# A change to a kernel

A Trainium2 kernel in Tile. Each change is traced through the code before it is run; then its result is given, and at the end why.

## The inputs

From the reference program:

~~~python
kernel_name = 'mk_decoder_preln_d1_seqx_r4_9d57a5'
~~~

The reference program's inputs, by name, type and shape:

~~~text
x: float32 [8, 256, 1024]
ctx_4096: float32 [8, 256, 1024]
L0_attn_Win: float32 [128, 1024]
L0_attn_bin: float32 [128]
L0_attn_ln1_w: float32 [4, 128]
L0_attn_ln1_b: float32 [4, 128]
L0_attn_phz_re: float32 [4, 128]
L0_attn_phz_im: float32 [4, 128]
L0_attn_lc_re: float32 [4, 128]
L0_attn_lc_im: float32 [4, 128]
L0_attn_sc_lin: float32 [4, 128]
L0_attn_ln2_w: float32 [4, 128]
L0_attn_ln2_b: float32 [4, 128]
L0_attn_W1: float32 [4, 512, 128]
L0_attn_b1: float32 [4, 512]
L0_attn_W2: float32 [4, 128, 512]
L0_attn_b2: float32 [4, 128]
L0_attn_lnl_w: float32 [128]
L0_attn_lnl_b: float32 [128]
L0_attn_Wout: float32 [1024, 128]
L0_attn_bout: float32 [1024]
L0_xattn_conv_w: float32 [1, 2, 7]
L0_xattn_bn_gamma: float32 [1]
L0_xattn_bn_beta: float32 [1]
L0_ffn_gate_w: float32 [1024, 8]
L0_ffn_expert_w: float32 [8, 1024, 1024]
~~~

## The kernel

This version passes the check below. Parts that the changes do not touch are left out, as marked.

~~~python
import itertools
from contextlib import ExitStack
import concourse.bass as bass
import concourse.tile as tile
from concourse import mybir
from concourse.masks import make_identity
from concourse._compat import with_exitstack
F32 = mybir.dt.float32
U8 = mybir.dt.uint8
I32 = mybir.dt.int32
AF = mybir.ActivationFunctionType
ALU = mybir.AluOpType
AX = mybir.AxisListType
P = 128
B, S, D = 8, 256, 1024
NT = B * S // P
DEPTH, DIM, DFF = 4, 128, 512
NK = D // P
NCH = 4
CT = 512
E = 8
EPS = 1e-5
TOPC = 154
DROP = S - TOPC
TILES = 4
MORE = B * S // P - TILES
LISTED = 26
ALWAYS = 4
BRANCHES = 8
FAR = 1 << 20
SENT = -3.4028234663852886e38
TINY = 1e-30
TAPS = 7
PARTS = 4
GH = B * NK // PARTS
TRIALS = 5
SHARE = -0.2563
REACH = 0.6
SLOPE = 84.0
_COLS = {}
_at = 0
for _name, _n in (
    ("bin", 1), ("ln1_w", DEPTH), ("ln1_b", DEPTH), ("phz_re", DEPTH), ("phz_im", DEPTH),
    ("lc_re", DEPTH), ("lc_im", DEPTH), ("sc_lin", DEPTH), ("ln2_w", DEPTH), ("ln2_b", DEPTH),
    ("b1", DEPTH * 4), ("b2", DEPTH), ("lnl_w", 1), ("lnl_b", 1),
    ("conv_w", 2 * TAPS), ("bn_gamma", 1), ("bn_beta", 1),
):
    _COLS[_name] = (_at, _n)
    _at += _n
NVEC = _at
@with_exitstack
def decoder_kernel(ctx: ExitStack, tc: tile.TileContext, x_t, x_rows, ctx_t, vecs, win_t, w1_t, w2_t, wout_t,
                   bout, gate_w, expert_w, out):
    nc = tc.nc
    const = ctx.enter_context(tc.tile_pool(name="const", bufs=1))
    until_routed = ctx.enter_context(ExitStack())
    xpool = until_routed.enter_context(tc.tile_pool(name="x", bufs=1, side="right"))
    maskp = ctx.enter_context(tc.tile_pool(name="mask", bufs=1))
    statp = ctx.enter_context(tc.tile_pool(name="stats", bufs=1))
    until_gates = ctx.enter_context(ExitStack())
    psum = until_gates.enter_context(tc.tile_pool(name="psum", bufs=2, space=bass.MemoryType.PSUM))
    tp_bufs, mm_bufs, st_bufs = 2, 3, 2
    def ps_tp():
        return psum.tile([P, CT], F32, tag="tp", name="ps_tp", bufs=tp_bufs)
    def ps_mm():
        return psum.tile([P, CT], F32, tag="mm", name="ps_mm", bufs=mm_bufs)
    def ps_st():
        return psum.tile([P, CT], F32, tag="st", name="ps_st", bufs=st_bufs)
    psum_cols = until_gates.enter_context(tc.tile_pool(name="psum_cols", bufs=1, space=bass.MemoryType.PSUM))
    shared = psum_cols.tile([P, 16, 32], F32, name="ps_cols")
    places = itertools.cycle(range(16))
    def ps_cols():
        return shared[:, next(places), :]
    ident = const.tile([P, P], F32, name="ident")
    make_identity(nc, ident)
    ones = const.tile([P, P], F32, name="ones")
    nc.gpsimd.memset(ones, 1.0)
    mean_x = const.tile([P, P], F32, name="mean_x")
    nc.gpsimd.memset(mean_x, 1.0 / D)
    mean_w = const.tile([P, 1], F32, name="mean_w")
    nc.gpsimd.memset(mean_w, 1.0 / DIM)
    root = const.tile([P, NT // NCH], F32, name="minus_half")
    nc.gpsimd.memset(root, -0.5)
    center = const.tile([P, P], F32, name="center")
    nc.vector.tensor_scalar(center, ident, 1.0 / DIM, None, ALU.subtract)
    eps_t = const.tile([P, 1], F32, name="eps_t")
    nc.gpsimd.memset(eps_t, EPS)
    upper = const.tile([P, P], F32, name="upper")
    nc.gpsimd.memset(upper, 1.0)
    nc.gpsimd.affine_select(out=upper, in_=upper, pattern=[[1, P]], compare_op=ALU.is_gt, fill=0.0,
                            base=0, channel_multiplier=-1)
    def numbered(name, pattern, n, base=0, step=1, pool=const):
        i = pool.tile([P, n], I32, name=f"{name}_i")
        nc.gpsimd.iota(i, pattern=pattern, base=base, channel_multiplier=step)
        f = pool.tile([P, n], F32, name=name)
        nc.gpsimd.tensor_copy(f, i)
        return f
    token = numbered("token", [[P, NT]], NT)
    ebase = numbered("ebase", [[TILES * P, E]], E, step=0)
    ejump = numbered("ejump", [[(MORE - TILES) * P, E]], E, base=(E - 1) * TILES * P, step=0)
    dram = ctx.enter_context(tc.tile_pool(name="dram", bufs=1, space=bass.MemoryType.DRAM))
    SLOTS = E * (TILES + MORE) * P
    meta = dram.tile([SLOTS + P, 2], F32, name="meta")
    normed_rows = dram.tile([B * S + P, D], F32, name="normed_rows")
    vec = const.tile([P, NVEC], F32, name="vec")
    nc.scalar.dma_start(out=vec, in_=vecs)
    gw = const.tile([P, NK, E], F32, name="gw")
    nc.scalar.dma_start(out=gw, in_=gate_w)
    bo = const.tile([P, NK], F32, name="bo")
    nc.scalar.dma_start(out=bo, in_=bout)
    def col(name, i=0):
        at, n = _COLS[name]
        return vec[:, at + i : at + i + 1]
    def cols(name):
        at, n = _COLS[name]
        return vec[:, at : at + n]
    xs = [xpool.tile([P, NK, CT], F32, tag=f"x{c}", name=f"x{c}") for c in range(NCH)]
    mean_of = const.tile([P, NT], F32, name="mean_of")
    inv_std = const.tile([P, NT], F32, name="inv_std")
    def over_features(rs):
        rb = ps_st()
        for q in range(4):
            nc.tensor.transpose(rb[:, q * P : (q + 1) * P], rs[:, q : q + 1].to_broadcast([P, P]), ident)
        return rb
    def after(ins, others, reason):
        for o in others:
            tc.add_manual_dep(ins, o.name, mybir.DependencyInfo(
                mybir.DependencyClass.Sync, mybir.DependencyReason.DATA), reason=reason)
    with ExitStack() as early:
        tkp = early.enter_context(tc.tile_pool(name="topk", bufs=1))
        v = nc.vector
        fails = tkp.tile([P, PARTS], F32, name="fails", bufs=1)
        place = tkp.tile([P, 8], F32, name="place", bufs=1)
        for r in range(8):
            nc.gpsimd.memset(place[:, r : r + 1], float(r + 1))
        power = tkp.tile([P, GH], F32, name="power", bufs=1)
        nc.gpsimd.memset(power, 0.5)
        def signs(n):
            return float(S - 2 * n)
        def load_ctx(hb):
            ctx_h = tkp.tile([P, GH, S], F32, tag="ctx", name="ctx", bufs=2)
            for q in range(GH // 4):
                b, g = divmod(hb * (GH // 4) + q, 2)
                nc.sync.dma_start(out=ctx_h[:, 4 * q : 4 * q + 4, :].rearrange("p j c -> p (j c)"),
                                  in_=ctx_t[b, g])
            return ctx_h
        ctxs = []
        def search(hb):
            ctx_h = ctxs[hb] if hb < len(ctxs) else load_ctx(hb)
            def small(name, n=1, dt=F32):
                shape = [P, GH] if n == 1 else [P, GH, n]
                return tkp.tile(shape, dt, tag=f"tk_{name}", name=f"tk_{name}", bufs=2)
            def pair(name, dt=F32):
                return tkp.tile([P, 2, GH], dt, tag=f"tk_{name}", name=f"tk_{name}", bufs=2)
            st = small("st", 6)
            for i in range(GH):
                v.bn_stats(st[:, i, :], ctx_h[:, i, :])
            sd = small("sd")
            v.tensor_scalar(sd, st[:, :, 2], 2.0 / S, TINY, ALU.mult, ALU.add)
            nc.gpsimd.tensor_tensor(sd, sd, power, ALU.pow)
            trial = pair("trial")
            ends = tkp.tile([P, 2, 2, GH], F32, tag="tk_ends", name="tk_ends", bufs=2)
            v.scalar_tensor_tensor(trial[:, 0], sd, -SHARE, st[:, :, 1], ALU.mult, ALU.subtract)
            v.scalar_tensor_tensor(ends[:, 0, 0], sd, REACH, trial[:, 0], ALU.mult, ALU.add)
            v.scalar_tensor_tensor(ends[:, 0, 1], sd, -REACH, trial[:, 0], ALU.mult, ALU.add)
# ... lines 166 to 168 left out
            for n in range(TRIALS - 1):
                for i in range(GH):
                    junk = tkp.tile([P, S], F32, tag="tkj", name="tkj")
# ... lines 172 to 175 left out
                v.tensor_scalar(is_high, trial[:, 1], signs(DROP), None, ALU.is_le)
                for side, which in enumerate((is_low, is_high)):
                    v.copy_predicated(ends[:, :, side], which.unsqueeze(1).to_broadcast([P, 2, GH]),
                                      trial)
                aim = DROP + (3.5 if n == TRIALS - 2 else 2.5)
                wide, r, w = pair("wide"), small("r"), small("w")
                v.tensor_tensor(wide, ends[:, :, 1], ends[:, :, 0], ALU.subtract)
# ... lines 183 to 190 left out
            for i in range(GH):
                hid = tkp.tile([P, S], F32, tag="hid", name="hid")
# ... lines 193 to 214 left out
            for i in range(GH):
                b, j = divmod(hb * GH + i, NK)
                v.tensor_scalar(mask[:, b, j, :], ctx_h[:, i, :], t[:, i : i + 1], None, ALU.is_ge)
            yield
        waiting = [search(hb) for hb in range(PARTS)]
# ... lines 220 to 234 left out
        smax = statp.tile([P, 2, B, NK], F32, name="smax")
        ssum = statp.tile([P, 2, B, NK], F32, name="ssum")
        def kept_and_dropped(c):
            for u in range(2):
                b = 2 * c + u
                for k in range(NK):
                    src = xs[c][:, k, u * S : (u + 1) * S]
                    comb = statp.tile([P, 2, S], F32, tag="comb", name="comb", bufs=3)
                    for st, (x0, x1, op) in enumerate(((src, mask[:, b, k, :], ALU.mult),
                                                       (src, comb[:, 0, :], ALU.subtract))):
                        nc.vector.tensor_tensor_reduce(comb[:, st, :], x0, x1, 1.0, SENT, op, ALU.max,
                                                       accum_out=smax[:, st, b, k : k + 1])
# ... lines 247 to 249 left out
        def normed_x1(c):
            rb = over_features(inv_std[:, 4 * c : 4 * c + 4])
            for g in range(2):
                o = slice(4 * g, 4 * g + 4)
                nc.vector.tensor_tensor(xs[c][:, o, :], xs[c][:, o, :],
                                        rb.unsqueeze(1).to_broadcast([P, 4, CT]), ALU.mult)
        with ExitStack() as dec:
            wp = dec.enter_context(tc.tile_pool(name="wdec", bufs=1))
            w1 = wp.tile([P, DEPTH, DFF], F32, name="w1")
            w2 = wp.tile([P, DEPTH, DFF // P, DIM], F32, name="w2")
            win = wp.tile([P, NK, DIM], F32, tag="w_io", name="win")
            b1 = wp.tile([P, DEPTH * 4], F32, name="b1f")
            b2 = wp.tile([P, DEPTH], F32, name="b2f")
            turned_w = wp.tile([P, DEPTH, DIM], F32, name="turned_w")
            h = [wp.tile([P, CT], F32, tag=f"h{c}", name=f"h{c}") for c in range(NCH)]
            turn = wp.tile([P, DEPTH, 2, S], F32, name="turn")
            decay = wp.tile([P, DEPTH], F32, name="decay")
            init_a = wp.tile([P, DEPTH], F32, name="init_a")
            init_b = wp.tile([P, DEPTH], F32, name="init_b")
            lp = dec.enter_context(tc.tile_pool(name="lay", bufs=2))
            def line_tile(name):
                return lp.tile([P, CT], F32, tag="y", name=name, bufs=4)
            def columns_std(cols, out_):
                ve = lp.tile([P, 4], F32, tag="ve", name="ve", bufs=4)
                nc.vector.tensor_scalar(ve, cols[:, 0:4], EPS, None, ALU.add)
                nc.gpsimd.tensor_tensor(out_, ve, root, ALU.pow)
            def wide_inverse_std(src, out_):
                acc = None
                for g in range(NK // 2):
                    sq = lp.tile([P, 2, CT], F32, tag="sq", name="sq")
                    nc.scalar.activation(sq, src[:, 2 * g : 2 * g + 2, :], AF.Square)
                    if acc is not None:
                        nc.gpsimd.tensor_tensor(sq, sq, acc, ALU.add)
# ... lines 283 to 290 left out
            def load_x(c):
                for g in range(2):
                    o = slice(4 * g, 4 * g + 4)
                    nc.sync.dma_start(out=xs[c][:, o, :], in_=x_t[c, :, o, :])
            rows = []
            def load_rows(c):
                r = maskp.tile([P, CT // P, D], F32, tag="mask", name="rows")
                nc.sync.dma_start(out=r, in_=x_rows[c])
                mv = lp.tile([P, 4, 2], F32, tag="mv", name="mv")
                for q in range(4):
                    st = lp.tile([P, 2, 6], F32, tag="bn", name="bn", bufs=2)
# ... lines 302 to 305 left out
                ve = lp.tile([P, 4], F32, tag="ve", name="ve", bufs=4)
                nc.vector.tensor_scalar(ve, mv[:, :, 1], EPS, None, ALU.add)
                rs = lp.tile([P, 4], F32, tag="rs0", name="rs0", bufs=4)
                nc.gpsimd.tensor_tensor(rs, ve, root, ALU.pow)
                rows.append(rs)
            load_rows(0)
            load_x(0)
# ... lines 313 to 322 left out
            mask = maskp.tile([P, B, NK, S], U8, tag="mask", name="mask")
            v = nc.vector
            def small(name):
                return wp.tile([P, DEPTH], F32, tag=f"tab_{name}", name=name)
            powers = []
            def phases(some):
# ... lines 329 to 332 left out
                for m, (pc, ps) in enumerate(powers):
                    n = 1 << m
                    lo, hi = slice(0, n), slice(n, 2 * n)
                    tmp = lp.tile([P, 2, 2, S], F32, tag="mi", name="tab_tmp")
# ... lines 337 to 410 left out
            off = wp.tile([P, NK], F32, name="off")
# ... lines 412 to 418 left out
            omm = lp.tile([P, CT], F32, tag="z", name="omm")
# ... lines 420 to 423 left out
            bin_c = wp.tile([P, 1], F32, name="bin_c")
            v.tensor_copy(bin_c, bp[:, 0:1])
            def start(c):
                hps = ps_tp()
                for k in range(NK):
                    nc.tensor.matmul(out=hps, lhsT=win[:, k, :], rhs=xs[c][:, k, :],
                                     start=(k == 0), stop=(k == NK - 1))
                rb = over_features(rows[c])
                rbs = lp.tile([P, CT], F32, tag="z", name="rbs")
                nc.scalar.copy(rbs, rb)
                v.tensor_tensor(h[c], hps, rbs, ALU.mult)
                nc.scalar.activation(h[c], h[c], AF.Identity, bias=bin_c)
            start(0)
            advance(2)
            t16 = wp.tile([P, 16], F32, name="t16")
# ... lines 439 to 455 left out
            def inverse_std(src):
                sq = line_tile("sq1")
                nc.scalar.activation(sq, src, AF.Square)
                st = ps_cols()
                for q in range(4):
                    nc.tensor.matmul(out=st[:, q : q + 1], lhsT=sq[:, q * P : (q + 1) * P], rhs=mean_w,
                                     start=True, stop=True)
                rs = lp.tile([P, 4], F32, tag="rs", name="rs", bufs=4)
                columns_std(st, rs)
                return over_features(rs)
            def both(v, dims):
                return v.unsqueeze(dims).to_broadcast([P, 2, 2, S])
            def recurrence(l, c):
                rb = inverse_std(h[c])
# ... lines 470 to 473 left out
                mi = lp.tile([P, 2, 2, S], F32, tag="mi", name="mi", bufs=2)
# ... lines 475 to 480 left out
                nc.vector.tensor_tensor(mi, mi, both(turn[:, l], 2), ALU.mult)
                return mi
            def second_norm(l, c, mi):
                xc = ps_mm()
# ... lines 485 to 492 left out
                z = lp.tile([P, CT], F32, tag="z", name="z")
                nc.vector.tensor_tensor(z, xc, rbs, ALU.mult)
                return xc, z
            def feedforward(l, c, xc, z):
                fs = []
                for f in range(DFF // P):
# ... lines 499 to 501 left out
                    ft = lp.tile([P, CT], F32, tag="f", name="f", bufs=4)
# ... lines 503 to 508 left out
            def put_out(c):
                at_c = slice(4 * c, 4 * c + 4)
                rb = inverse_std(h[c])
                z = lp.tile([P, CT], F32, tag="z", name="z")
# ... lines 513 to 528 left out
            def weights_out():
                wo = wp.tile([P, NK, DIM], F32, tag="w_io", name="wo")
# ... lines 531 to 536 left out
                wo_mean = wp.tile([P, 1], F32, name="wo_mean")
# ... lines 538 to 543 left out
                bo_mean = wp.tile([P, 1], F32, name="bo_mean")
                v.tensor_reduce(bo_mean, bp[:, 0:NK], AX.X, ALU.add)
                v.tensor_scalar(bo, bo, bo_mean, None, ALU.subtract)
                for g in range(2):
# ... lines 548 to 551 left out
                    off = lp.tile([P, CT], F32, tag="z", name="off")
                    v.tensor_scalar(off, om, 1.0 / DIM, 1.0 / DIM, ALU.mult, ALU.add)
                    v.tensor_tensor(wo[:, o, :].rearrange("p k d -> p (k d)"),
                                    wo[:, o, :].rearrange("p k d -> p (k d)"), off, ALU.subtract)
                return wo, wo_mean, bo_mean
            cells = [(l, c) for l in range(DEPTH) for c in range(NCH)]
            last = len(cells) - NCH
# ... lines 559 to 579 left out
        bad = tkp.tile([P, 1], F32, name="bad", bufs=1)
# ... lines 581 to 583 left out
        any_ = tkp.tile([1, 1], I32, name="any", bufs=1)
        v.tensor_copy(any_, bp[0:1, 0:1])
        wrong = nc.values_load(any_[0:1, 0:1], min_val=0, max_val=P)
    with tc.If(wrong != 0):
        with tc.tile_pool(name="slow", bufs=2) as tkp:
            for b in range(B):
                for g in range(2):
                    raw = tkp.tile([P, 4, S], F32, tag="raw", name="raw", bufs=1)
                    nc.sync.dma_start(out=raw.rearrange("p j c -> p (j c)"), in_=ctx_t[b, g])
                    t = tkp.tile([P, 4, S], F32, tag="tk", name="tk")
                    nc.scalar.mul(t, raw[:, :, ::-1], -1.0)
                    for j in range(4):
                        w = t[:, j, :]
                        left = DROP
                        while left > 0:
                            m8 = tkp.tile([P, 8], F32, tag="m8", name="m8", bufs=4)
# ... lines 600 to 603 left out
                            left -= 8
                    nc.vector.tensor_scalar(mask[:, b, 4 * g : 4 * g + 4, :], t[:, :, ::-1], SENT,
                                            None, ALU.is_gt)
        for c in range(NCH):
            kept_and_dropped(c)
    ep = ctx.enter_context(tc.tile_pool(name="route", bufs=2))
    ROWS = SLOTS // P + 1
    vacant_i = ep.tile([P, ROWS], I32, name="vacant_i", bufs=1)
    nc.gpsimd.iota(vacant_i, pattern=[[1, ROWS]], base=0, channel_multiplier=1)
    vacant = ep.tile([P, ROWS, 2], F32, name="vacant", bufs=1)
    nc.gpsimd.memset(vacant, 0.0)
    nc.gpsimd.tensor_copy(vacant[:, :, 0], vacant_i)
    past = ep.tile([P, ROWS], F32, name="past", bufs=1)
# ... lines 617 to 621 left out
    zero = ep.tile([P, D // 4], F32, name="zero", bufs=1)
# ... lines 623 to 628 left out
    gwm = ep.tile([P, E], F32, name="gwm", bufs=1)
    nc.vector.tensor_copy(gwm, mp[:, 0:E])
    gwc = ep.tile([P, NK, E], F32, name="gwc", bufs=1)
    nc.vector.tensor_tensor(gwc, gw, gwm.unsqueeze(1).to_broadcast([P, NK, E]), ALU.subtract)
    std = ep.tile([P, NT], F32, name="std", bufs=1)
    nc.vector.reciprocal(std, inv_std)
    until_sorted = ExitStack()
    with tc.tile_pool(name="xattn", bufs=2) as cp:
        NC = B * NK
# ... lines 638 to 640 left out
        for base, edge in ((1, 0), (-1, 7)):
            m = cp.tile([P, P], F32, tag=f"sh{edge}", name=f"sh{edge}", bufs=1)
            nc.gpsimd.memset(m, 0.0)
            if base == 1:
                nc.gpsimd.tensor_copy(m[:, 1:P], ident[:, 0 : P - 1])
            else:
                nc.gpsimd.tensor_copy(m[:, 0 : P - 1], ident[:, 1:P])
            nc.gpsimd.memset(m.rearrange("p (g e) -> p g e", e=NK)[:, :, edge : edge + 1], 0.0)
            sh.append(m)
        HALO = TAPS // 2
        lines = []
        for src in (smax, ssum):
            tp = ps_tp()
            nc.tensor.transpose(tp[:, 0:P], src.rearrange("p s b j -> p (s b j)"), ident)
            r = cp.tile([P, P + 2 * HALO], F32, tag="row", name="row")
            nc.vector.tensor_copy(r[:, HALO : HALO + P], tp[:, 0:P])
# ... lines 657 to 665 left out
        z = cp.tile([P, P], F32, name="zc", bufs=1)
        for ch in range(2):
            for k in range(TAPS):
                w = col("conv_w", ch * TAPS + k)
                if ch == 0 and k == 0:
                    nc.vector.tensor_scalar(z, lines[0][:, 0:P], w, None, ALU.mult)
                else:
                    nc.vector.scalar_tensor_tensor(z, lines[ch][:, k : k + P], w, z, ALU.mult, ALU.add)
        half = cp.tile([P, P], F32, name="half", bufs=1)
# ... lines 675 to 678 left out
        def stream_mean(src):
            one = cp.tile([P, 1], F32, tag="one", name="one")
            nc.vector.tensor_reduce(one, src, AX.X, ALU.add)
            mp = ps_st()
            nc.tensor.matmul(out=mp[:, 0:1], lhsT=half, rhs=one, start=True, stop=True)
            got = cp.tile([P, 1], F32, tag="got", name="got")
            nc.vector.tensor_copy(got, mp[:, 0:1])
            return got
        nc.vector.tensor_scalar(z, z, stream_mean(z), None, ALU.subtract)
        zq = cp.tile([P, P], F32, name="zq", bufs=1)
        nc.vector.tensor_tensor(zq, z, z, ALU.mult)
        sd = cp.tile([P, 1], F32, name="bn_sd", bufs=1)
        nc.scalar.activation(sd, stream_mean(zq), AF.Sqrt, bias=eps_t)
        rsd = cp.tile([P, 1], F32, name="bn_rs", bufs=1)
# ... lines 693 to 695 left out
        ga = cp.tile([P, P], F32, name="ga", bufs=1)
# ... lines 697 to 699 left out
        gT = cp.tile([P, 2, B, NK], F32, name="gT", bufs=1)
        nc.vector.tensor_copy(gT.rearrange("p s b j -> p (s b j)"), tp[:, 0:P])
        gd = cp.tile([P, B, NK], F32, name="gd", bufs=1)
        nc.vector.tensor_tensor(gd, gT[:, 0], gT[:, 1], ALU.subtract)
        lg = ep.tile([P, NT, 2 * E], F32, name="lg", bufs=1)
        nc.gpsimd.memset(lg, SENT)
        pay = ep.tile([P, 2, NT, 2], F32, name="pay", bufs=1)
        for m in range(2):
            nc.vector.tensor_copy(pay[:, m, :, 0], token)
        count = ep.tile([P, E], F32, name="count", bufs=1)
        TC = NT // NCH
        def grid(name, bufs=2):
            return ep.tile([P, TC, E], F32, tag=name, name=name, bufs=bufs)
        def over_experts(v):
            return v.unsqueeze(2).to_broadcast([P, TC, E])
        scatters = []
        def route(c, before):
            at_c = slice(TC * c, TC * c + TC)
            mv = ep.tile([P, TC, 2], F32, tag="ts_mv", name="ts_mv")
# ... lines 719 to 723 left out
            lline = ep.tile([E, CT], F32, tag="lline", name="lline")
            nc.scalar.copy(lline, lrow[0:E, :])
            lt = ps_st()
            for q in range(TC):
# ... lines 728 to 730 left out
                pt = psum.tile([P, 2, CT], F32, tag="x2", name="ps_x2")
                for k in range(NK):
                    nc.tensor.transpose(pt[:, k // 4, (k % 4) * P : (k % 4 + 1) * P], xs[c][:, k, o], ident)
                row = ep.tile([P, D], F32, tag="row", name="row", bufs=8)
                tiles.append(row)
                st = ep.tile([P, 2, 6], F32, tag="ts_st", name="ts_st", bufs=4)
                for g in range(2):
                    nc.scalar.activation(row[:, g * CT : (g + 1) * CT], pt[:, g, :], AF.Identity,
                                         bias=mean_of[:, i : i + 1])
                    nc.vector.bn_stats(st[:, g, :], row[:, g * CT : (g + 1) * CT])
                nc.vector.bn_aggr(mv[:, q, :], st)
                nc.scalar.dma_start(out=out[i * P : (i + 1) * P, :], in_=row)
            rs = ep.tile([P, TC], F32, tag="ts_rs", name="ts_rs")
            nc.vector.tensor_scalar(rs, mv[:, :, 1], EPS, None, ALU.add)
            nc.gpsimd.tensor_tensor(rs, rs, root, ALU.pow)
            nm = ep.tile([P, TC], F32, tag="ts_nm", name="ts_nm")
            nc.vector.scalar_tensor_tensor(nm, mv[:, :, 0], -1.0, rs, ALU.mult, ALU.mult)
            nc.vector.tensor_tensor(lg[:, at_c, 0:E], lt[:, 0 : TC * E].rearrange("p (q e) -> p q e", q=TC),
                                    over_experts(rs), ALU.mult)
            for q, row in enumerate(tiles):
                i = TC * c + q
                xn = ep.tile([P, D], F32, tag="normed", name="normed", bufs=2)
                nc.scalar.activation(xn, row, AF.Identity, bias=nm[:, q : q + 1], scale=rs[:, q : q + 1])
                nc.sync.dma_start(out=normed_rows[i * P : (i + 1) * P, :], in_=xn)
            m8 = ep.tile([P, TC, 8], F32, tag="top8", name="top8")
            left = ep.tile([P, TC, 2 * E], F32, tag="leftover", name="leftover")
            df, wt, sel = grid("df"), grid("wt"), grid("sel")
            for q in range(TC):
                nc.vector.max(m8[:, q, :], lg[:, TC * c + q, 0:E])
            nc.vector.tensor_tensor(df, lg[:, at_c, 0:E], m8[:, :, 0:1].to_broadcast([P, TC, E]),
                                    ALU.subtract)
            nc.scalar.activation(df, df, AF.Exp)
            nc.vector.memset(m8[:, :, 2:8], SENT)
            for q in range(TC):
                nc.vector.match_replace(left[:, q, :], m8[:, q, :], lg[:, TC * c + q, :], SENT)
            nc.vector.tensor_scalar(sel, left[:, :, 0:E], SENT, None, ALU.is_le)
            nc.vector.tensor_tensor(wt, sel, df, ALU.mult)
            tot = ep.tile([P, TC], F32, tag="tot", name="tot")
            nc.vector.tensor_reduce(tot, wt, AX.X, ALU.add)
            nc.vector.reciprocal(tot, tot)
            nc.vector.tensor_tensor(wt, wt, over_experts(tot), ALU.mult)
            rank = ps_st()
            for q in range(TC):
                o = slice(q * E, (q + 1) * E)
                first = before is None
                nc.tensor.matmul(out=rank[:, o], lhsT=upper, rhs=sel[:, q, :], start=True, stop=first)
                if not first:
                    nc.tensor.matmul(out=rank[:, o], lhsT=ones, rhs=before, start=False, stop=True)
                upto = ep.tile([P, E], F32, tag="upto", name="upto", bufs=6)
                if first:
                    nc.vector.tensor_copy(upto, sel[:, q, :])
                else:
                    nc.vector.tensor_tensor(upto, before, sel[:, q, :], ALU.add)
                before = upto
            rank = rank[:, 0 : TC * E].rearrange("p (q e) -> p q e", q=TC)
            slot, key = grid("slot"), grid("key")
            by_e = ebase.unsqueeze(1).to_broadcast([P, TC, E])
            nc.vector.scalar_tensor_tensor(slot, rank, float(TILES * P),
                                           ejump.unsqueeze(1).to_broadcast([P, TC, E]), ALU.is_ge, ALU.mult)
            nc.vector.tensor_tensor(slot, slot, rank, ALU.add)
            nc.vector.tensor_tensor(slot, slot, by_e, ALU.add)
            nc.vector.tensor_scalar(key, sel, -float(FAR), float(FAR), ALU.mult, ALU.add)
            nc.vector.tensor_tensor(key, key, by_e, ALU.add)
            low = ep.tile([P, TC], F32, tag="low", name="low")
            nc.vector.tensor_reduce(low, key, AX.X, ALU.min)
            isa, isb = grid("isa"), grid("isb")
            nc.vector.tensor_tensor(isa, key, over_experts(low), ALU.is_equal)
            nc.vector.tensor_tensor(isb, sel, isa, ALU.subtract)
            places = []
            for m, (which, what) in enumerate(((isa, slot), (isb, slot), (isa, wt), (isb, wt))):
                prod = grid("prod")
                nc.vector.tensor_tensor(prod, which, what, ALU.mult)
                got = ep.tile([P, TC], F32, tag=f"got{m}", name=f"got{m}")
                nc.vector.tensor_reduce(got, prod, AX.X, ALU.add)
                if m < 2:
                    at = ep.tile([P, TC], I32, tag=f"at{m}", name=f"at{m}", bufs=NCH)
                    nc.vector.tensor_copy(at, got)
                    places.append(at)
                else:
                    nc.vector.tensor_copy(pay[:, m - 2, at_c, 1], got)
            for q in range(TC):
                for m, at in enumerate(places):
                    move = nc.gpsimd.indirect_dma_start(
                        out=meta, out_offset=bass.IndirectOffsetOnAxis(ap=at[:, q : q + 1], axis=0),
                        in_=pay[:, m, TC * c + q, :], in_offset=None, bounds_check=SLOTS - 1,
                        oob_is_err=False).ins
                    for other in scatters:
                        tc.declare_no_dep(move, other, reason="distinct slots")
                    after(move, empty, "vacant first")
                    scatters.append(move)
            return before
        until_gates.close()
        st_bufs = 4
        psum = until_sorted.enter_context(tc.tile_pool(name="psum_rows", bufs=2, space=bass.MemoryType.PSUM))
        def gated(c):
            sb = over_features(std[:, TC * c : TC * c + TC])
            for u in range(2):
                b = 2 * c + u
                for g in range(2):
                    gate = cp.tile([P, 4, S], F32, tag="gate", name="gate", bufs=4)
                    for j in range(4):
                        k = 4 * g + j
                        nc.scalar.activation(gate[:, j, :], mask[:, b, k, :], AF.Identity,
                                             bias=gT[:, 1, b, k : k + 1], scale=gd[:, b, k : k + 1])
                    o = slice(u * S, (u + 1) * S)
                    nc.vector.tensor_tensor(gate, gate, sb[:, o].unsqueeze(1).to_broadcast([P, 4, S]), ALU.add)
                    x2 = xs[c][:, 4 * g : 4 * g + 4, o]
                    nc.vector.tensor_tensor(x2, x2, gate, ALU.mult)
        before = None
        gated(0)
        for c in range(NCH):
            if c + 1 < NCH:
                gated(c + 1)
            before = route(c, before)
        total = ps_st()
        nc.tensor.matmul(out=total[:, 0:E], lhsT=ones, rhs=before, start=True, stop=True)
        nc.vector.tensor_copy(count, total[:, 0:E])
    until_routed.close()
    until_sorted.close()
    tp_bufs, mm_bufs, st_bufs = 2, 4, 2
    psum = ctx.enter_context(tc.tile_pool(name="psum_exp", bufs=2, space=bass.MemoryType.PSUM))
    wpool = ctx.enter_context(tc.tile_pool(name="wexp", bufs=5))
    KH = NK // 2
    sp_ = ctx.enter_context(tc.tile_pool(name="slots", bufs=2))
    tb = ctx.enter_context(tc.tile_pool(name="list", bufs=1))
    def load_weights(e):
        ws = []
        for g in range(2):
            for kh in range(2):
                w = wpool.tile([P, KH, CT], F32, tag="w", name="w")
                nc.sync.dma_start(
                    out=w,
                    in_=expert_w[e, kh * KH * P : (kh + 1) * KH * P, g * CT : (g + 1) * CT].rearrange(
                        "(k p) o -> p k o", p=P))
                ws.append(w)
        return [[ws[2 * g + k // KH][:, k % KH, :] for g in range(2)] for k in range(NK)]
    def gather_weights(rows):
        ws = []
        for k in range(NK):
            if k % 2 == 0:
                w = wpool.tile([P, 2, D], F32, tag="w", name="w")
            nc.gpsimd.indirect_dma_start(
                out=w[:, k % 2, :], out_offset=None, in_=expert_w.rearrange("e k o -> (e k) o"),
                in_offset=bass.IndirectOffsetOnAxis(ap=rows[:, k : k + 1], axis=0),
                bounds_check=E * D - 1)
            ws.append([w[:, k % 2, g * CT : (g + 1) * CT] for g in range(2)])
        return ws
    def gathered(token):
        src = sp_.tile([P, D], F32, tag="src", name="src", bufs=4)
        nc.gpsimd.indirect_dma_start(
            out=src, out_offset=None, in_=normed_rows,
            in_offset=bass.IndirectOffsetOnAxis(ap=token, axis=0), bounds_check=B * S + P - 1)
        return src
    def apply(ws, src, token, weight):
        xT = sp_.tile([P, D], F32, tag="xT", name="xT", bufs=3)
        for g in range(2):
            tp = ps_tp()
            for k in range(4):
                kk = 4 * g + k
                nc.tensor.transpose(tp[:, k * P : (k + 1) * P], src[:, kk * P : (kk + 1) * P], ident)
            if g == 0:
                nc.scalar.copy(xT[:, 0:CT], tp)
            else:
                nc.vector.tensor_copy(xT[:, CT:D], tp)
        y = sp_.tile([P, D], F32, tag="y", name="y", bufs=3)
        for g in range(2):
            op = ps_mm()
            for k in range(NK):
                nc.tensor.matmul(out=op, lhsT=xT[:, k * P : (k + 1) * P], rhs=ws[k][g], start=(k == 0),
                                 stop=(k == NK - 1))
            o = slice(g * CT, (g + 1) * CT)
            if g == 0:
                nc.scalar.mul(y[:, o], op, weight)
            else:
                nc.vector.tensor_scalar(y[:, o], op, weight, None, ALU.mult)
        nc.gpsimd.indirect_dma_start(
            out=out, out_offset=bass.IndirectOffsetOnAxis(ap=token, axis=0),
            in_=y, in_offset=None, bounds_check=B * S + P - 1, compute_op=ALU.add)
    FIRST = E * TILES
    filled = ep.tile([FIRST, P, 2], F32, name="filled", bufs=1)
    fetch = nc.sync.dma_start(out=filled, in_=meta[0 : FIRST * P].rearrange("(j p) w -> j p w", p=P)).ins
    after(fetch, scatters, "slots filled")
    to = ep.tile([P, FIRST], I32, name="to", bufs=1)
    wgt = ep.tile([P, FIRST], F32, name="wgt", bufs=1)
    for m, what in enumerate((to, wgt)):
        tp = ps_st()
        nc.tensor.transpose(tp[:, 0:FIRST], filled[:, :, m], ident[0:FIRST, 0:FIRST])
        nc.vector.tensor_copy(what, tp[:, 0:FIRST])
    AHEAD = 3
    jobs = [(to[:, j : j + 1], wgt[:, j : j + 1]) for j in range(FIRST)]
    srcs = [gathered(jobs[j][0]) for j in range(AHEAD)]
    expert = numbered("expert", [[1, E], [0, MORE]], E * MORE, step=0, pool=tb)
    further = numbered("further", [[1, E * MORE]], E * MORE, base=-MORE * E, step=0, pool=tb)
    limit = numbered("limit", [[P, MORE]], MORE, base=TILES * P, step=0, pool=tb)
    listed = numbered("listed", [[1, LISTED]], LISTED, base=1, step=0, pool=tb)
    lane = numbered("lane", [[0, LISTED]], LISTED, pool=tb)
    feature = numbered("feature", [[0, LISTED], [P, NK]], LISTED * NK, pool=tb)
    v = nc.vector
    M = E * MORE
    some = tb.tile([P, E, MORE], F32, name="some")
    v.tensor_tensor(some, count.unsqueeze(2).to_broadcast([P, E, MORE]),
                    limit.unsqueeze(1).to_broadcast([P, E, MORE]), ALU.is_gt)
    some = some.rearrange("p e i -> p (e i)")
    number = tb.tile([P, M], F32, name="number")
    v.tensor_tensor_scan(number, ones[:, 0:1].to_broadcast([P, M]), some, 0.0, ALU.mult, ALU.add)
    length = tb.tile([P, 1], I32, name="length")
    v.tensor_copy(length, number[:, M - 1 : M])
    found = tb.tile([P, 2, LISTED], F32, name="found")
    for m, what in enumerate((further, expert)):
        held = tb.tile([P, M], F32, name=f"held{m}")
        v.tensor_tensor(held, some, what, ALU.mult)
        hit = tb.tile([P, LISTED, M], F32, tag="hit", name="hit")
        v.tensor_tensor(hit, number.unsqueeze(1).to_broadcast([P, LISTED, M]),
                        listed.unsqueeze(2).to_broadcast([P, LISTED, M]), ALU.is_equal)
        v.tensor_tensor(hit, hit, held.unsqueeze(1).to_broadcast([P, LISTED, M]), ALU.mult)
        v.tensor_reduce(found[:, m, :], hit, AX.X, ALU.add)
    at = tb.tile([P, LISTED], F32, name="at")
    v.scalar_tensor_tensor(at, found[:, 0, :], float(P), lane, ALU.mult, ALU.add)
    v.tensor_scalar(at, at, float(SLOTS), None, ALU.add)
    slots = tb.tile([P, LISTED], I32, name="slots")
    v.tensor_copy(slots, at)
    rowf = tb.tile([P, LISTED, NK], F32, name="rowf")
    v.scalar_tensor_tensor(rowf, found[:, 1, :].unsqueeze(2).to_broadcast([P, LISTED, NK]), float(D),
                           feature.rearrange("p (j k) -> p j k", k=NK), ALU.mult, ALU.add)
    rows = tb.tile([P, LISTED, NK], I32, name="rows")
    v.tensor_copy(rows, rowf)
    def tokens_of(slot):
        got = tb.tile([P, 2], F32, tag="got", name="got", bufs=2)
        read = nc.gpsimd.indirect_dma_start(
            out=got, out_offset=None, in_=meta, in_offset=bass.IndirectOffsetOnAxis(ap=slot, axis=0),
            bounds_check=SLOTS + P - 1).ins
        after(read, scatters, "slots filled")
        token = tb.tile([P, 1], I32, tag="token", name="token_x", bufs=ALWAYS + 2)
        v.tensor_copy(token, got[:, 0:1])
        weight = tb.tile([P, 1], F32, tag="weight", name="weight_x", bufs=ALWAYS + 2)
        v.tensor_copy(weight, got[:, 1:2])
        return token, weight
    order = []
    for e in range(E):
        order += [(e, j) for j in range(e * TILES, (e + 1) * TILES)]
        m = e - (E - 1 - ALWAYS)
        if 0 <= m < ALWAYS:
            order.append((E + m, FIRST + m))
    for m in range(ALWAYS):
        jobs.append(tokens_of(slots[:, m : m + 1]))
    ws, holds = None, None
    for n, (e, j) in enumerate(order):
        if holds != e:
            ws = load_weights(e) if e < E else gather_weights(rows[:, e - E, :])
            holds = e
        if n + AHEAD < len(order):
            srcs.append(gathered(jobs[order[n + AHEAD][1]][0]))
        apply(ws, srcs[n], *jobs[j])
    def further_tile(slot, row):
        token, weight = tokens_of(slot)
        ws = gather_weights(row)
        apply(ws, gathered(token), token, weight)
    n = nc.values_load(length[0:1, 0:1], min_val=0, max_val=LISTED)
    with ExitStack() as nest:
        for m in range(ALWAYS, BRANCHES):
            nest.enter_context(tc.If(n > m))
            further_tile(slots[:, m : m + 1], rows[:, m, :])
        nest.enter_context(tc.If(n > BRANCHES))
        with tc.For_i(BRANCHES, LISTED) as m:
            slot = tb.tile([P, 1], I32, tag="slot1", name="slot1")
            v.tensor_copy(slot, slots[:, bass.ds(m, 1)])
            row = tb.tile([P, NK], I32, tag="row1", name="row1")
            v.tensor_copy(row, rows[:, bass.ds(m, 1), :].rearrange("p a k -> p (a k)"))
            further_tile(slot, row)
def _laid_out(i):
    import numpy as np
    i = {k: np.asarray(v) for k, v in i.items()}
    a = {k[len("L0_attn_"):]: v for k, v in i.items() if k.startswith("L0_attn_")}
    vec = np.empty((P, NVEC), np.float32)
    def put(name, value):
        at, n = _COLS[name]
        vec[:, at : at + n] = value
    for name in ("ln1_w", "ln1_b", "phz_re", "phz_im", "lc_re", "lc_im", "sc_lin", "ln2_w", "ln2_b",
                 "b2"):
        put(name, a[name].T)
    for name in ("bin", "lnl_w", "lnl_b"):
        put(name, a[name][:, None])
    put("b1", a["b1"].reshape(DEPTH * 4, P).T)
    put("conv_w", i["L0_xattn_conv_w"].reshape(1, -1))
    put("bn_gamma", i["L0_xattn_bn_gamma"].reshape(1, 1))
    put("bn_beta", i["L0_xattn_bn_beta"].reshape(1, 1))
    ctx_t = i["ctx_4096"].reshape(B, S, 2, 4, P).transpose(0, 2, 4, 3, 1)
    return {
        "x_t": i["x"].reshape(NCH, CT, NK, P).transpose(0, 3, 2, 1),
        "x_rows": i["x"].reshape(NCH, CT // P, P, D).transpose(0, 2, 1, 3),
        "ctx_t": ctx_t.reshape(B, 2, P, 4 * S),
        "vecs": vec,
        "win_t": a["Win"].T.reshape(NK, P, DIM).transpose(1, 0, 2),
        "w1_t": a["W1"].transpose(2, 0, 1),
        "w2_t": a["W2"].reshape(DEPTH, DIM, DFF // P, P).transpose(3, 0, 2, 1),
        "wout_t": a["Wout"].T,
        "bout": a["bout"].reshape(NK, P).T,
        "gate_w": i["L0_ffn_gate_w"].reshape(NK, P, E).transpose(1, 0, 2),
        "expert_w": i["L0_ffn_expert_w"],
    }
def kernel(**inputs):
    import numpy as _np
    import concourse.bacc as _bacc
    import concourse.tile as _tile
    from concourse import mybir as _mybir
    from concourse.bass_utils import run_bass_kernel_spmd as _run
    nc = _bacc.Bacc("TRN2", target_bir_lowering=False, num_devices=1)
    arrays, args = {}, []
    for name, a in _laid_out(inputs).items():
        a = _np.ascontiguousarray(a)
        arrays[f"in_{name}_dram"] = a
        args.append(nc.dram_tensor(f"in_{name}_dram", a.shape, _mybir.dt.from_np(a.dtype), kind="ExternalInput").ap())
    args.append(nc.dram_tensor("out_0_dram", (B * S + P, D), F32, kind="ExternalOutput").ap())
    with _tile.TileContext(nc) as tc:
        decoder_kernel(tc, *args)
    r = _run(nc, [arrays], core_ids=[0])
    return r.results[0]["out_0_dram"][: B * S].reshape(B, S, D)
~~~

## The check

Each version is built for the chip and then run in the instruction-level simulator with its race detector on. The run must end, and the outputs must be finite and agree with the reference within bounds. A version can fail by a data race, a semaphore race, a deadlock, NaN or inf, wrong values, a read of memory that it has not written, or a refusal by the build. The simulator fills memory that was never written with NaN and refuses most reads of bytes that still belong to an earlier tile. Tile gives a tile its slot at its first write; tiles of one tag take their slots in the order in which the code first writes them, while other ready work may be reordered; a deadlock over slots is found when the kernel is built.

## Change 1, to the kernel above

~~~diff
--- before.py
+++ after.py
@@ -849,7 +849,7 @@
     until_sorted.close()
     tp_bufs, mm_bufs, st_bufs = 2, 4, 2
     psum = ctx.enter_context(tc.tile_pool(name="psum_exp", bufs=2, space=bass.MemoryType.PSUM))
-    wpool = ctx.enter_context(tc.tile_pool(name="wexp", bufs=5))
+    wpool = ctx.enter_context(tc.tile_pool(name="wexp", bufs=8))
     KH = NK // 2
     sp_ = ctx.enter_context(tc.tile_pool(name="slots", bufs=2))
     tb = ctx.enter_context(tc.tile_pool(name="list", bufs=1))
@@ -981,22 +981,23 @@
         if n + AHEAD < len(order):
             srcs.append(gathered(jobs[order[n + AHEAD][1]][0]))
         apply(ws, srcs[n], *jobs[j])
-    def further_tile(slot, row):
+    def fetched(slot, row):
         token, weight = tokens_of(slot)
         ws = gather_weights(row)
-        apply(ws, gathered(token), token, weight)
+        return ws, gathered(token), token, weight
+    ready = fetched(slots[:, ALWAYS : ALWAYS + 1], rows[:, ALWAYS, :])
     n = nc.values_load(length[0:1, 0:1], min_val=0, max_val=LISTED)
     with ExitStack() as nest:
         for m in range(ALWAYS, BRANCHES):
             nest.enter_context(tc.If(n > m))
-            further_tile(slots[:, m : m + 1], rows[:, m, :])
+            apply(*(ready if m == ALWAYS else fetched(slots[:, m : m + 1], rows[:, m, :])))
         nest.enter_context(tc.If(n > BRANCHES))
         with tc.For_i(BRANCHES, LISTED) as m:
             slot = tb.tile([P, 1], I32, tag="slot1", name="slot1")
             v.tensor_copy(slot, slots[:, bass.ds(m, 1)])
             row = tb.tile([P, NK], I32, tag="row1", name="row1")
             v.tensor_copy(row, rows[:, bass.ds(m, 1), :].rearrange("p a k -> p (a k)"))
-            further_tile(slot, row)
+            apply(*fetched(slot, row))
 def _laid_out(i):
     import numpy as np
     i = {k: np.asarray(v) for k, v in i.items()}
~~~

### Trace

1. Diff, in order.
 - `wpool` goes from `bufs=5` to `bufs=8`: tag "w", 8 KiB per partition per slot.
 - `further_tile` becomes `fetched`, which returns `ws, gathered(token), token, weight` without applying. Tags "got", "token", "weight", "w" and "src".
 - `ready = fetched(...)` for list entry 4 moves ahead of `values_load` and the Ifs.
 - The If for m=4 runs `apply(*ready)`; m=5..7 and the loop fetch and apply in place.

2. Does 24 KiB more fit? A sum in bytes, small tiles rounded to 32.
 - const 3648, mask 16384 and stats 512+512+3×2048=7168 give 27200.
 - route: fixed tiles 4832; `row` 32768, `normed` 8192, `lline` 4096 and the small ring tiles 4096; `filled`, `to`, `wgt` 1280. That is 55264, running 82464.
 - wexp 8×8192=65536, running 148000.
 - slots: src 16384, xT 12288, y 12288, running 188960.
 - list: numbered tables 3840, `hit` 9984, the rest 4224, running 207008.
 - Usable is about 208 KiB by the Trainium skill's SBUF page, so about 5,800 bytes remain. The x pool has closed by `until_routed.close()`. Left-out lines (247 to 249, 617 to 621, inside `route`) could add tiles; the printed ones fit.

3. Do moved addresses collide with older tiles? wexp now ends near 148000 and the following pools run into the bytes that held `xs`. With five buffers the total was about 182 KB, also past about 147 KB, where the right-side x pool starts. These are tile accesses, so Tile orders their first writes behind the old pool's accessors. Closed by automatic dependencies.

4. Slots of "w". Each `load_weights` takes 4 tiles and each `gather_weights` takes 4 (a new one when `k % 2 == 0`). First trip: expert 0 takes four and expert 1 the other four; a later weight set waits for the applies two sets back. `ready` takes four while the last expert's four may still be read. Inside the Ifs, m=5 takes the other four, whose applies precede in code.
 Question: if ready's tiles count as held until the outer If ends, does m=6 block? m=6 needs four, and m=5's four are allocated and finished inside the nest, so eight suffices even then. For the loop body the same four serve. No cycle.

5. Slots of the other tags.
 - "src" has 4. `srcs` run three ahead: at n=0 the fourth is gathered and then apply 0 frees one; at a middle trip one frees per trip; the order has 32+4=36 entries. Ready's is the 37th, after apply 35 in code, and needs src 32's slot, already applied. Inside the Ifs one is taken per tile, three others being available.
 - "token" and "weight" have 6: four for the ALWAYS jobs, a fifth for ready, a sixth for m=5. m=6 reuses one whose job was applied before the nest.
 - "got" has 2 and is read immediately by two `tensor_copy` lines. Closed.

6. Does the early fetch read written, legal data when n is 4 or less? `found` is then zero for entry 4, so `at` = 0×128 + lane + 16384, which is below `SLOTS + P`=16512. `meta` has exactly that many rows. The ALWAYS jobs read this same padding whenever fewer than four tiles are listed. `vacant` has 129 columns of 128, covering it; its DMA lines are left out. The read carries `after(read, scatters, "slots filled")`, retained within `tokens_of`. `rows` for expert 0 are below 1024 and in bounds. Nothing is added to `out`, since `apply` sits in the If.

7. With n above 4, is entry 4 unchanged? `slots[:, 4:5]` and `rows[:, 4, :]` are the former operands, written by `v.tensor_copy` earlier. `normed_rows` is complete before: the FIRST gathers depend on it too. The arguments match `apply(ws, src, token, weight)`; `ws[k][g]` survives as eight pairs. `e`, `n` and `m` are not used by `fetched`, so rebinding `n` does no harm.

8. Crossing the If: gathers run on gpsimd outside; PE reads `ws` and `src` inside, and the final scatter reads `token`. Tile emits the waits in the branch. A skipped branch leaves completed DMAs unread, which the kernel-tail drain covers. The later branches are nested in `n > 4`, so no user of reused slots runs with ready's apply skipped. The additive scatters to `out` keep code order through that tensor's tracking; the Trainium skill's DMA page warns that overlapping accumulates lose writes, and the hoist moves no scatter.

9. Weighing: semantics and slots hold. The riskiest new access is the PE read in the If of tiles gathered outside it, closed by Tile's dependency on `ready` and the nesting of `n > m`. The residual doubt is the roughly 5.7 KiB of space left against unseen tiles. A pass is expected.

Verdict before the run: it passes the check (chance of passing: 80 in 100).

### Result

The version deadlocked.

~~~text
DeadlockException: Deadlock detected!
Tile w_9589 (needed by I-9580, BassTileConditionalBlock from kernel.py::990) is waiting for a slot of tag 'w' (without tag= or offset=, a tile's tag is its name) of pool 'wexp' (bufs=8); only 4 of that tag's slots are held (by w_9496, w_9503, w_9510, w_9517), but this control-flow block can't start until as many are free as its body uses.
If the tiles on a line above must be live at the same time, raise bufs= for their tag or give some of them another tag.
  line 1045, in kernel: with _tile.TileContext(nc) as tc:
~~~

## Trying a fix

Steps 4 and 5 counted slots tile by tile, but the message counts them for the whole block: it "can't start until as many are free as its body uses". The four held tiles of 'wexp' are likely the four of `ready`. Their last use, `apply(*ready ...)`, is inside the outer If, so they stay held until it ends. The body draws four tiles each for m=5, 6, 7 and the loop, enough to use all `bufs=8`, while only four can be free. The hoisted `ready = fetched(...)` line set this off. Tag "src" has the same slip: four body tiles for `bufs=4`, one slot held. "token" and "weight" pass, 1+4 against 6; "got" is released before the block. A repair must keep `ready` off the body's tags without more space. Two alternating weight tags of four keep all eight buffers; the finished "normed" ring can hold ready's rows.

~~~diff
--- before.py
+++ after.py
@@ -850,13 +850,13 @@
     tp_bufs, mm_bufs, st_bufs = 2, 4, 2
     psum = ctx.enter_context(tc.tile_pool(name="psum_exp", bufs=2, space=bass.MemoryType.PSUM))
-    wpool = ctx.enter_context(tc.tile_pool(name="wexp", bufs=8))
+    wpool = ctx.enter_context(tc.tile_pool(name="wexp", bufs=4))
     KH = NK // 2
     sp_ = ctx.enter_context(tc.tile_pool(name="slots", bufs=2))
     tb = ctx.enter_context(tc.tile_pool(name="list", bufs=1))
-    def load_weights(e):
+    def load_weights(e, tag):
         ws = []
         for g in range(2):
             for kh in range(2):
-                w = wpool.tile([P, KH, CT], F32, tag="w", name="w")
+                w = wpool.tile([P, KH, CT], F32, tag=tag, name="w")
                 nc.sync.dma_start(
                     out=w,
@@ -865,9 +865,9 @@
                 ws.append(w)
         return [[ws[2 * g + k // KH][:, k % KH, :] for g in range(2)] for k in range(NK)]
-    def gather_weights(rows):
+    def gather_weights(rows, tag):
         ws = []
         for k in range(NK):
             if k % 2 == 0:
-                w = wpool.tile([P, 2, D], F32, tag="w", name="w")
+                w = wpool.tile([P, 2, D], F32, tag=tag, name="w")
             nc.gpsimd.indirect_dma_start(
                 out=w[:, k % 2, :], out_offset=None, in_=expert_w.rearrange("e k o -> (e k) o"),
@@ -876,6 +876,6 @@
             ws.append([w[:, k % 2, g * CT : (g + 1) * CT] for g in range(2)])
         return ws
-    def gathered(token):
-        src = sp_.tile([P, D], F32, tag="src", name="src", bufs=4)
+    def gathered(token, pool=sp_, tag="src", bufs=4):
+        src = pool.tile([P, D], F32, tag=tag, name="src", bufs=bufs)
         nc.gpsimd.indirect_dma_start(
             out=src, out_offset=None, in_=normed_rows,
@@ -975,16 +975,19 @@
         jobs.append(tokens_of(slots[:, m : m + 1]))
     ws, holds = None, None
+    turns = itertools.cycle(("w0", "w1"))
     for n, (e, j) in enumerate(order):
         if holds != e:
-            ws = load_weights(e) if e < E else gather_weights(rows[:, e - E, :])
+            turn = next(turns)
+            ws = load_weights(e, turn) if e < E else gather_weights(rows[:, e - E, :], turn)
             holds = e
         if n + AHEAD < len(order):
             srcs.append(gathered(jobs[order[n + AHEAD][1]][0]))
         apply(ws, srcs[n], *jobs[j])
-    def fetched(slot, row):
+    def fetched(slot, row, wtag="w1", **where):
         token, weight = tokens_of(slot)
-        ws = gather_weights(row)
-        return ws, gathered(token), token, weight
-    ready = fetched(slots[:, ALWAYS : ALWAYS + 1], rows[:, ALWAYS, :])
+        ws = gather_weights(row, wtag)
+        return ws, gathered(token, **where), token, weight
+    ready = fetched(slots[:, ALWAYS : ALWAYS + 1], rows[:, ALWAYS, :], wtag="w0",
+                    pool=ep, tag="normed", bufs=2)
     n = nc.values_load(length[0:1, 0:1], min_val=0, max_val=LISTED)
     with ExitStack() as nest:
~~~

The main order loads twelve weight sets, so the last one takes "w1" and `ready` takes "w0", freed by the set before. Of the weight and source tags the block then draws only "w1" and "src", neither held by `ready`. The weight pool stays at 65536 bytes and "normed" adds none. The new risks are the two rings in place of one and the reuse of a route ring; both follow ordinary release order. A count of "token" slots stricter than four for the body would remain a danger. Chance of passing: 86 in 100.

The patched version passed the check.

The pass confirms that the block starts once `ready` is off its weight and source tags; the patched version was not run on a chip. It cures the fault for the check and keeps the early fetch. The nest gives up half the weight buffers, "w1" alone. "must keep `ready` off the body's tags" is too strong: "token" and "weight" are still shared, with slots enough. The "src" hunk is not proven alone.

## Why change 1 failed

The rule comes from the message: a control-flow block starts only when, for each tag, the slots its body newly takes are free. Nested Ifs and the loop count as part of that body. How the builder caps a body that writes more tiles than the tag has slots is not printed.

Before the change the nest was protected because each "w" tile written ahead of it was read only by applies that also stand ahead of it.

On a chip. The build stops while the instructions are being ordered, so no program exists and nothing reaches a chip.

The trace in hindsight. Step 4 went wrong. It asked whether ready's tiles block the nest, then allotted slots trip by trip inside it: "m=5 takes the other four", "so eight suffices even then". That assumed that a block can start and take slots as its body proceeds. An If's contents are scheduled as a discrete unit, so the slots it newly takes must be free before it starts.

Step 5 makes the same assumption for "src". By the same rule that tag could stall too, though the message names only "w" and it was not run alone; the patched version takes ready's rows from "normed". "token" and "weight" do fit, as step 5 concludes, and the patched version passes with both unchanged. Step 9 then repeats the false result of step 4 when it says that "semantics and slots hold", and it puts the remaining doubt on space instead of on slots.

To carry over. When a fetch is hoisted out of a Tile If while its use stays inside, count per tag the slots left free at the entry against what the block's body, nested blocks included, newly takes. A body that writes more tiles than the tag has slots can still start when none is held, as the kernel before the change did. Tiles that stay held until the outer If ends cannot supply the slots that a nested block, which does not use them, needs to start.
